# A change to a kernel

A Trainium2 kernel in raw Bass. Each change is traced through the code before it is run; then its result is given, and at the end why.

## The inputs

From the reference program:

~~~python
kernel_name = 'mk_metaformer_d1_conv_nchw256_r4_a75ec5'
_drawn_inputs = setup_inputs
def setup_inputs(seed: int=0):
    np.random.seed(seed)
    _w = jnp.asarray
    def _rec_inputs():
        import jax
        import jax.numpy as jnp
        _gk = jax.random.key(seed)
        x = 7.22e-05 + 1 * jax.random.normal(jax.random.fold_in(_gk, 1), (8, 64, 16, 16), jnp.float32)
        return x
    x = _rec_inputs()
    def _L0_conv_setup():
        import jax, jax.numpy as jnp
        import numpy as np
        key = jax.random.key(seed)
        ks = jax.random.split(key, 7)
        B, C, H, W = (8, 64, 16, 16)
        Ck, Cv, Co = (32, 32, 64)
        s = lambda fan_in: 1.0 / np.sqrt(fan_in)
        return {'x': jax.random.normal(ks[0], (B, C, H, W), dtype=jnp.float32), 'w_kq': jax.random.normal(ks[1], (Ck, C), dtype=jnp.float32) * s(C), 'b_kq': jax.random.normal(ks[2], (Ck,), dtype=jnp.float32) * s(C), 'w_v': jax.random.normal(ks[3], (Cv, C), dtype=jnp.float32) * s(C), 'b_v': jax.random.normal(ks[4], (Cv,), dtype=jnp.float32) * s(C), 'w_o': jax.random.normal(ks[5], (Co, Cv), dtype=jnp.float32) * s(Cv), 'b_o': jax.random.normal(ks[6], (Co,), dtype=jnp.float32) * s(Cv)}
    _L0_conv_all = _L0_conv_setup()
    _L0_conv_in = {k: v for k, v in _L0_conv_all.items() if k in ('w_kq', 'b_kq', 'w_v', 'b_v', 'w_o', 'b_o')}
    del _L0_conv_all
    def _L0_ffn_setup():
        import jax, jax.numpy as jnp
        import numpy as np
        N_EXPERTS = 8
        TOP_K = 2
        key = jax.random.key(seed)
        ks = jax.random.split(key, 5)
        B, T, C, E, H = (8, 512, 64, 8, 682)
        scale = 1.0 / np.sqrt(C)
        return {'x': jax.random.normal(ks[0], (B, T, C), dtype=jnp.float32), 'router_w': jax.random.normal(ks[1], (E, C), dtype=jnp.float32) * scale, 'w1': jax.random.normal(ks[2], (E, H, C), dtype=jnp.float32) * scale, 'w2': jax.random.normal(ks[3], (E, C, H), dtype=jnp.float32) * (1.0 / np.sqrt(H)), 'w3': jax.random.normal(ks[4], (E, H, C), dtype=jnp.float32) * scale}
    _L0_ffn_all = _L0_ffn_setup()
    _L0_ffn_in = {k: v for k, v in _L0_ffn_all.items() if k in ('router_w', 'w1', 'w2', 'w3')}
    del _L0_ffn_all
    return {'x': x, 'L0_conv_w_kq': _L0_conv_in['w_kq'], 'L0_conv_b_kq': _L0_conv_in['b_kq'], 'L0_conv_w_v': _L0_conv_in['w_v'], 'L0_conv_b_v': _L0_conv_in['b_v'], 'L0_conv_w_o': _L0_conv_in['w_o'], 'L0_conv_b_o': _L0_conv_in['b_o'], 'L0_ffn_router_w': _L0_ffn_in['router_w'], 'L0_ffn_w1': _L0_ffn_in['w1'], 'L0_ffn_w2': _L0_ffn_in['w2'], 'L0_ffn_w3': _L0_ffn_in['w3']}
def setup_inputs(seed=0):
    import zlib
    import numpy as np
    out = dict(_drawn_inputs(seed))
    spreads = {}
    factors = {'L0_conv_b_kq': 4.796}
    for name, (base, spread) in spreads.items():
        noise = np.random.default_rng([zlib.crc32(name.encode()), seed]).standard_normal(out[name].shape)
        drawn = base * np.exp(spread * noise) if base else spread * noise
        out[name] = jnp.asarray(drawn.astype(out[name].dtype))
    for name, factor in factors.items():
        out[name] = (out[name] * factor).astype(out[name].dtype)
    return out
~~~

## The kernel

This version passes the check below. Parts that the changes do not touch are left out, as marked.

~~~python
from contextlib import ExitStack
import concourse.bass as bass
from concourse import mybir
F32 = mybir.dt.float32
F32R = mybir.dt.float32r
ALU = mybir.AluOpType
ACT = mybir.ActivationFunctionType
AX = mybir.AxisListType
B, C, N = 8, 64, 256
CK = 32
E, H = 8, 682
P = 128
TILES = B * N // P
BLK = 512
NBLK = B * N // BLK
TPB = BLK // P
BPB = BLK // N
PAIRS = E // 2
CHUNKS = -(-2 * H // P)
SEAM = H // P
SLOTS = SEAM + 1
PW = CHUNKS * P
STEPS = PAIRS * CHUNKS
LAG = 4
# ... lines 25 to 31 stand in the diff
        def sem(name):
            return ctx.enter_context(nc.semaphore(name))
# ... lines 34 to 41 stand in the diff
        w3_raw = sb("w3_raw", [P, 2, PW])
        w2_raw = sb("w2_raw", [P, 2, 2 * SLOTS, C])
# ... lines 44 to 75 stand in the diff
        expo = sb("expo", [P, TILES, E])
        picked = sb("picked", [P, TILES, E])
        gates = sb("gates", [P, TILES, 2, E], F32R)
        gate_stage = sb("gate_stage", [P, TPB, 2 * E])
        gateT = sb("gateT", [2 * E, BLK], F32R)
        act_sb = sb("act_sb", [P, 2, BLK])
        hid = sb("hid", [P, RING, BLK])
        hid_hi = sb("hid_hi", [P, RING, BLK], F32R)
        hid_lo = sb("hid_lo", [P, RING, BLK], F32R)
# ... lines 85 to 90 stand in the diff
        consts_loaded = sem("consts_loaded")
        raw_loaded = [sem("raw_loaded0"), sem("raw_loaded1")]
        stored = sem("stored")
        consts_made = sem("consts_made")
        pool_step = sem("pool_step")
        dve_step = sem("dve_step")
        dve_consts = sem("dve_consts")
# ... lines 98 to 112 stand in the diff
        tn_ready = sem("tn_ready")
        tnT_done = sem("tnT_done")
        hi_ready, lo_ready = sem("t_hi_ready"), sem("t_lo_ready")
        tT_done, tT_copied = sem("tT_done"), sem("tT_copied")
        logits_done, logits_copied = sem("logits_done"), sem("logits_copied")
# ... lines 118 to 127 left out
        gateT_done = sem("gateT_done")
        bank6_read = sem("bank6_read")
        spread_done, spread_copied = sem("spread_done"), sem("spread_copied")
# ... lines 131 to 139 stand in the diff
        def cols(k):
            return slice(BLK * k, BLK * (k + 1))
# ... lines 142 to 158 left out
        def run_blocks(eng, tick):
# ... lines 160 to 164 left out
            for place in range(ROT, STEPS + TAIL):
                tick(NBLK - 1, place, first=False, tail=place >= STEPS)
        block = ctx.enter_context(nc.Block())
        @block.sync
        def _(sp):
# ... lines 170 to 177 stand in the diff
                    sp.dma_start(router_raw[C:P, :], router_t).then_inc(consts_loaded, 16)
            for q in range(PAIRS):
                r = q % 2
                if q >= 2:
                    sp.wait_ge(w_lo_made, 3 * (q - 1))
                for raw, src in ((w1_raw, w1_t), (w3_raw, w3_t)):
                    for half in range(2):
                        sp.dma_start(raw[C * half:C * half + C, r, :], src[:, q, :]).then_inc(raw_loaded[r], 16)
                sp.dma_start(w2_raw[:, r, :, :], w2_t[:, q, :, :]).then_inc(raw_loaded[r], 16)
            with sp.Fori(0, NBLK - 1) as blk:
                sp.wait_ge(bank6_read, blk * 2 + 3)
                sp.dma_start(out[:, bass.ds(blk * BPB, BPB), :],
                             tT[:, bass.ds(blk * BLK, BLK)].rearrange("c (b n) -> c b n", n=N)).then_inc(stored, 16)
            sp.wait_ge(bank6_read, 2 * NBLK)
            sp.dma_start(out[:, BPB * (NBLK - 1):, :],
                         tT[:, cols(NBLK - 1)].rearrange("c (b n) -> c b n", n=N)).then_inc(stored, 16)
            sp.wait_ge(stored, 16 * NBLK)
        @block.gpsimd
# ... lines 196 to 218 stand in the diff
                    nc.gpsimd.tensor_tensor(lo, raw[C:P, r, :], lo.bitcast(F32), ALU.subtract).then_inc(w_lo_made, 1)
                pool.wait_ge(w_hi_made, 3 * q + 3)
                pool.wait_ge(w_lo_made, 3 * q + 2)
# ... lines 222 to 232 stand in the diff
                    return
                n = step_no(base, place)
                pool.wait_ge(hid_hi_made, n + 1)
                if not (first and place < RING):
                    pool.wait_ge(hid_used, n - RING + 1)
                nc.gpsimd.tensor_tensor(hid_lo[:, s % RING, :], hid[:, s % RING, :],
                                        hid_hi[:, s % RING, :].bitcast(F32), ALU.subtract).then_inc(hid_lo_pool, 1)
# ... lines 240 to 255 stand in the diff
                    act.wait_ge(probsT_done, b - 1)
# ... lines 257 to 273 stand in the diff
                nc.scalar.copy(w1_split[:, q, :], w1_raw[:, r, :]).then_inc(w_hi_made, 1)
# ... lines 275 to 295 stand in the diff
                s = place % STEPS
                n = step_no(base, place)
                if not tail:
                    act.wait_ge(h1_done, n + 1)
                    if not (first and place < 2):
                        act.wait_ge(hid_done, n - 1)
                    nc.scalar.activation(act_sb[:, s % 2, :], H1_BANK[s % 2][:], ACT.Silu).then_inc(silu_done, 1)
                if place >= 1 and place <= STEPS or not tail and not (first and place == 0):
# ... lines 304 to 307 left out
                    nc.scalar.copy(hid_hi[:, r, :], hid[:, r, :]).then_inc(hid_hi_made, 1)
                if s in SPREAD_COPY_AT and not tail:
# ... lines 310 to 314 left out
                    nc.scalar.copy(gate_b[:, e % 2, :], bank[7][:]).then_inc(spread_copied, 1)
            run_blocks(act, tick)
        @block.vector
        def _(dve):
            steps = [0]
            def chain(ins):
# ... lines 321 to 420 stand in the diff
            chain(nc.vector.tensor_reduce(top, logits[:], AX.X, ALU.max))
            nc.vector.tensor_tensor(picked[:], logits[:], per_e(top), ALU.subtract).then_inc(shifted, 1)
            other = logits[:].unsqueeze(2).to_broadcast([P, TILES, E, E])
            own = logits[:].unsqueeze(3).to_broadcast([P, TILES, E, E])
            nc.vector.tensor_tensor(cmp_gt, other, own, ALU.is_gt).then_inc(dve_step, 1)
            chain(nc.vector.tensor_tensor(cmp_eq, other, own, ALU.is_equal))
            steps[0] += 1
            dve.wait_ge(dve_step, steps[0])
# ... lines 429 to 435 left out
            nc.vector.tensor_reduce(chosen, picked[:], AX.X, ALU.add).then_inc(dve_step, 1)
# ... lines 437 to 443 left out
            nc.vector.tensor_tensor(gates[:, :, 1, :], picked[:], gates[:, :, 0, :].bitcast(F32),
                                    ALU.subtract).then_inc(gates_ready, 1)
            dve.wait_ge(gates_ready, 1)
            def tick(base, place, first, tail):
# ... lines 448 to 463 left out
                if s == 2 and not tail:
                    dve.wait_ge(gateT_done, base + blk + 1)
                    if not first:
                        dve.wait_ge(spread_done, (base + blk) * E)
                    nc.vector.tensor_copy(gateT[:], bank[6][0:2 * E, :]).then_inc(bank6_read, 1)
# ... lines 469 to 476 left out
                if s in GATE_AT:
                    e, late = GATE_AT[s]
                    of = blk - late
                    if of >= 0 and not (tail and of > 0):
# ... lines 481 to 483 left out
                        if e == 0:
                            if not first:
                                dve.wait_ge(fold_done, base + of)
                            nc.vector.tensor_tensor(acc[:], Y_BANK[e % 2][:], gate_b[:, e % 2, :],
                                                    ALU.mult).then_inc(y_gated, 1)
                        else:
                            nc.vector.tensor_tensor(gated[:], Y_BANK[e % 2][:], gate_b[:, e % 2, :],
                                                    ALU.mult).then_inc(y_gated, 1)
                            dve.wait_ge(y_gated, ee + 1)
                            if e > 1:
                                dve.wait_ge(acc_added, (base + of) * (E - 1) + e - 1)
                            nc.vector.tensor_tensor(acc[:], acc[:], gated[:], ALU.add).then_inc(acc_added, 1)
                if s == RESULT_AT and not first and not (tail and blk == 0):
                    dve.wait_ge(fold_done, base + blk)
                    res = tT[:, bass.ds((base + blk - 1) * BLK, BLK)]
                    nc.vector.tensor_tensor(res, bank[6][0:C, :], res, ALU.add).then_inc(bank6_read, 1)
            run_blocks(dve, tick)
# ... lines 501 to 608 stand in the diff
                q, j = divmod(s, CHUNKS)
                if place < STEPS and j == 0 and (first or base is NBLK - 1 or True):
                    pe.wait_ge(w_hi_made, 3 * (q + 1))
                    pe.wait_ge(w_lo_made, 3 * (q + 1))
                own = bass.ds((base + blk) * BLK, BLK)
                for split, banks, freed, done in ((w1_split, H1_BANK, silu_done, h1_done),
# ... lines 615 to 619 left out
                    nc.tensor.matmul(banks[s % 2][:], w, t_lo[:, own], start=False, stop=True).then_inc(done, 1)
            def down(base, place, first):
# ... lines 622 to 626 left out
                for side, slot in slots:
                    if slot == 0 and not (first and q == 0):
                        pe.wait_ge(y_gated, (base + blk) * E + 2 * q + side - 1)
                    w = w2_split[:, 2 * SLOTS * q + SLOTS * side + slot, :, :]
                    nc.tensor.matmul(Y_BANK[side][:], w, hid_hi[:, s % RING, :], start=(slot == 0), stop=False)
                    ins = nc.tensor.matmul(Y_BANK[side][:], w, hid_lo[:, s % RING, :], start=False,
                                           stop=(slot == SEAM))
                ins.then_inc(hid_used, 1)
            def tick(base, place, first, tail):
# ... lines 636 to 638 left out
                if s == 1 and not tail:
# ... lines 640 to 642 left out
                    for t in range(TPB):
                        ins = nc.tensor.transpose(bank[6][0:2 * E, P * t:P * (t + 1)], gate_stage[:, t, :], ident[:])
                    ins.then_inc(gateT_done, 1)
                if s in SPREAD_AT and not tail:
                    e = SPREAD_AT[s]
                    ee = base * E + blk * E + e
                    if e == 0:
                        pe.wait_ge(bank6_read, 1 if first else (base + blk) * 2)
                    if not (first and e == 0):
                        pe.wait_ge(spread_copied, ee)
                    nc.tensor.matmul(bank[7][:], pick_gate[:, e, :], gateT[:], start=True,
                                     stop=True).then_inc(spread_done, 1)
                if place >= LAG and (not tail or place - LAG < STEPS):
                    down(base, place - LAG, first)
                if s == FOLD_AT and not first and not (tail and blk == 0):
# ... lines 658 to 666 stand in the diff
    from concourse.bass_utils import run_bass_kernel_spmd
    a = {k: np.asarray(v) for k, v in inputs.items()}
    def experts(w):
        w = w.reshape(PAIRS, 2 * H, C).transpose(2, 0, 1)
        return np.concatenate([w, np.zeros((C, PAIRS, PW - 2 * H), w.dtype)], axis=2)
    w2 = np.zeros((PAIRS, 2, SLOTS * P, C), a["L0_ffn_w2"].dtype)
    rows = a["L0_ffn_w2"].transpose(0, 2, 1).reshape(PAIRS, 2, H, C)
    w2[:, 0, 0:H] = rows[:, 0]
    at = H - SEAM * P
# ... lines 676 to 683 stand in the diff
        "w1_t": experts(a["L0_ffn_w1"]),
        "w3_t": experts(a["L0_ffn_w3"]),
        "w2_t": w2.reshape(PAIRS, 2 * SLOTS, P, C).transpose(2, 0, 1, 3),
# ... lines 687 to 694 left out
~~~

## The check

Each version is built for the chip and then run in the instruction-level simulator with its race detector on. The run must end, and the outputs must be finite and agree with the reference within bounds. A version can fail by a data race, a semaphore race, a deadlock, NaN or inf, wrong values, a read of memory that it has not written, or a refusal by the build. The simulator fills memory that was never written with NaN and refuses most reads of bytes that still belong to an earlier tile.

## Change 1, to the kernel above

~~~diff
--- before.py
+++ after.py
@@ -25,7 +25,7 @@
 RING = 4
 ROT = 16
 DVE_LO = [s for s in range(STEPS) if s % 4 == 3]
-def metaformer(nc, x_tok, wk_aug, wv_aug, wo_t, b_o, router_t, w1_t, w3_t, w2_t, out):
+def metaformer(nc, x_tok, wk_t, b_kq, w_v, b_v, wo_t, b_o, router_t, w1_t, w3_t, w2_t, out):
     with ExitStack() as ctx:
         def sb(name, shape, dt=F32):
             return ctx.enter_context(nc.sbuf_tensor(name, shape, dt))
@@ -34,8 +34,8 @@
         bank = [ctx.enter_context(nc.psum_tensor(f"bank{i}", [P, BLK], F32)) for i in range(8)]
         ident = sb("ident", [P, P])
         earlier = sb("earlier", [P, E, E])
-        neg_half = sb("neg_half", [P, TPB])
-        last_row = sb("last_row", [1, C + 1])
+        neg_half = sb("neg_half", [P, TILES])
+        ones_row = sb("ones_row", [1, P])
         pick_gate = sb("pick_gate", [2 * E, E, P], F32R)
         fold = sb("fold", [P, C])
         w1_raw = sb("w1_raw", [P, 2, PW])
@@ -44,32 +44,33 @@
         w1_split = sb("w1_split", [P, PAIRS, PW], F32R)
         w3_split = sb("w3_split", [P, PAIRS, PW], F32R)
         w2_split = sb("w2_split", [P, PAIRS * 2 * SLOTS, 2, C], F32R)
-        wk = sb("wk", [C + 1, CK])
-        wv = sb("wv", [CK, C + 1])
+        wk_raw = sb("wk_raw", [P, CK])
+        wk = sb("wk", [P, CK], F32R)
+        bk = sb("bk", [CK, 1])
+        wv = sb("wv", [CK, 2, C])
+        bv = sb("bv", [CK, 1])
         wo = sb("wo", [CK, C])
         bo = sb("bo", [1, C])
-        wu = sb("wu", [C + 1, C + 1])
+        wu = sb("wu", [P, C], F32R)
         router_raw = sb("router_raw", [P, E])
         router = sb("router", [P, E], F32R)
         x_sb = sb("x_sb", [P, TILES, C])
-        xn = sb("xn", [P, TILES, C])
+        x_bias = sb("x_bias", [P, TILES, C])
         t_sb = sb("t_sb", [P, TILES, C])
         tn = sb("tn", [P, 2, TPB, 2, C])
-        cent = sb("cent", [P, TPB, C])
-        sq = sb("sq", [P, TPB, C])
-        mean = sb("mean", [P, TPB])
-        ssq = sb("ssq", [P, TPB])
+        cent = sb("cent", [P, TILES, C])
+        sq = sb("sq", [P, TILES, C])
+        mean = sb("mean", [P, TILES])
+        ssq = sb("ssq", [P, TILES])
         var = sb("var", [P, 2, TILES])
         rstd = sb("rstd", [P, 2, TILES])
-        xT = sb("xT", [C + 1, 2, BLK])
-        kq = sb("kq", [CK, 2, BLK])
         t_hi = sb("t_hi", [P, NBLK * BLK], F32R)
         t_lo = sb("t_lo", [P, NBLK * BLK], F32R)
         tT = sb("tT", [C, NBLK * BLK])
-        u_sb = sb("u_sb", [P, TILES, C + 1])
+        u_hi = sb("u_hi", [P, TILES, C + 2], F32R)
+        u_lo = sb("u_lo", [P, TILES, C + 2], F32R)
         neg_max = sb("neg_max", [P, B, 2])
-        probs = sb("probs", [P, 2, 2, N])
-        probsT = sb("probsT", [P, 2, 2, N])
+        bias = sb("bias", [P, C])
         inv_sum = sb("inv_sum", [P, B, 2])
         logits = sb("logits", [P, TILES, E])
         small = sb("small", [P, 5, TILES])
@@ -85,6 +86,13 @@
         gate_b = sb("gate_b", [P, 2, BLK])
         gated = sb("gated", [P, BLK])
         acc = sb("acc", [P, BLK])
+        x_hi = t_hi[:].rearrange("p (k n) -> p k n", n=BLK)
+        x_lo = t_lo[:].rearrange("p (k n) -> p k n", n=BLK)
+        probs = act_sb[:].rearrange("p r (i n) -> p r i n", n=N)
+        probsT_hi = hid_hi[:, 0:2, :].rearrange("p r (j n) -> p r j n", n=N)
+        probsT_lo = hid_lo[:, 0:2, :].rearrange("p r (j n) -> p r j n", n=N)
+        kq_hi, kq_lo = hid_hi[0:CK, 2:4, :], hid_lo[0:CK, 2:4, :]
+        xn = hid[:].rearrange("p r (t h c) -> p (r t) h c", h=2, c=C)
         cmp_gt = hid[:, 0:2, :].rearrange("p a (t e f) -> p (a t) e f", e=E, f=E)
         cmp_eq = hid[:, 2:4, :].rearrange("p a (t e f) -> p (a t) e f", e=E, f=E)
         x_loaded = [sem(f"x_loaded{k}") for k in range(NBLK)]
@@ -98,15 +106,16 @@
         var_ready = sem("var_ready")
         rstd_ready = sem("rstd_ready")
         xn_ready = sem("xn_ready")
-        xT_done, xT_copied = sem("xT_done"), sem("xT_copied")
-        kq_done, kq_copied = sem("kq_done"), sem("kq_copied")
-        u_done, u_copied = sem("u_done"), sem("u_copied")
-        wu_done, wu_copied = sem("wu_done"), sem("wu_copied")
+        xT_done, x_hi_ready, x_lo_ready = sem("xT_done"), sem("x_hi_ready"), sem("x_lo_ready")
+        kq_done, kq_hi_ready, kq_lo_ready = sem("kq_done"), sem("kq_hi_ready"), sem("kq_lo_ready")
+        u_done, u_hi_ready, u_lo_ready = sem("u_done"), sem("u_hi_ready"), sem("u_lo_ready")
+        wu_done, bias_done, bias_added = sem("wu_done"), sem("bias_done"), sem("bias_added")
+        bias_copied = sem("bias_copied")
         sim_done = sem("sim_done")
         max_ready = sem("max_ready")
         probs_ready = sem("probs_ready")
         probsT_done = sem("probsT_done")
-        probsT_copied = [sem("probsT_copied_dve"), sem("probsT_copied_act")]
+        probsT_hi_ready, probsT_lo_ready = sem("probsT_hi_ready"), sem("probsT_lo_ready")
         attn_done = sem("attn_done")
         sum_inverted = sem("sum_inverted")
         t_ready = sem("t_ready")
@@ -131,9 +140,10 @@
         y_gated = sem("y_gated")
         acc_added = sem("acc_added")
         fold_done = sem("fold_done")
-        S_BANK, PT_BANK, O_BANK = bank[0:2], bank[2:4], bank[4:6]
+        S_BANK, PT_BANK, O_BANK, U_BANK = bank[0:2], bank[2:4], bank[4], bank[5]
+        T_BANK, K_BANK = bank[6], bank[7]
         H1_BANK, H3_BANK, Y_BANK = bank[0:2], bank[2:4], bank[4:6]
-        CONST_DMAS = 6
+        CONST_DMAS = 10
         RAW_DMAS = 5
         def tiles(k):
             return slice(TPB * k, TPB * (k + 1))
@@ -170,8 +180,12 @@
             for k in range(NBLK):
                 sp.dma_start(x_sb[:, tiles(k), :], x_tok[:, tiles(k), :]).then_inc(x_loaded[k], 16)
                 if k == 0:
-                    sp.dma_start(wk[:], wk_aug).then_inc(consts_loaded, 16)
-                    sp.dma_start(wv[:], wv_aug).then_inc(consts_loaded, 16)
+                    sp.dma_start(wk_raw[0:C, :], wk_t).then_inc(consts_loaded, 16)
+                    sp.dma_start(wk_raw[C:P, :], wk_t).then_inc(consts_loaded, 16)
+                    sp.dma_start(bk[:], b_kq).then_inc(consts_loaded, 16)
+                    sp.dma_start(wv[:, 0, :], w_v).then_inc(consts_loaded, 16)
+                    sp.dma_start(wv[:, 1, :], w_v).then_inc(consts_loaded, 16)
+                    sp.dma_start(bv[:], b_v).then_inc(consts_loaded, 16)
                     sp.dma_start(wo[:], wo_t).then_inc(consts_loaded, 16)
                     sp.dma_start(bo[:], b_o).then_inc(consts_loaded, 16)
                     sp.dma_start(router_raw[0:C, :], router_t).then_inc(consts_loaded, 16)
@@ -196,23 +210,21 @@
         def _(pool):
             nc.gpsimd.memset(ident[:], 0.0).then_inc(pool_step, 1)
             nc.gpsimd.memset(earlier[:], 1.0).then_inc(pool_step, 1)
-            nc.gpsimd.memset(last_row[:], 0.0).then_inc(pool_step, 1)
             nc.gpsimd.memset(neg_half[:], -0.5).then_inc(consts_made, 1)
-            pool.wait_ge(pool_step, 3)
+            pool.wait_ge(pool_step, 2)
             nc.gpsimd.affine_select(out=ident[:], in_=ident[:], compare_op=ALU.not_equal, fill=1.0, base=0,
                                     pattern=[[-1, P]], channel_multiplier=1).then_inc(consts_made, 1)
             nc.gpsimd.affine_select(out=earlier[:], in_=earlier[:], compare_op=ALU.is_gt, fill=0.0, base=0,
                                     pattern=[[1, E], [-1, E]], channel_multiplier=0).then_inc(consts_made, 1)
-            nc.gpsimd.memset(last_row[:, C:C + 1], 1.0).then_inc(consts_made, 1)
-            def inverse_deviation(norm, k):
-                n = norm * TPB + 0
-                pool.wait_ge(var_ready, ORDER.index((norm, k)) + 1)
-                nc.gpsimd.tensor_tensor(rstd[:, norm, tiles(k)], var[:, norm, tiles(k)], neg_half[:, 0:TPB],
+            def inverse_deviation(n, norm, own):
+                pool.wait_ge(var_ready, n + 1)
+                nc.gpsimd.tensor_tensor(rstd[:, norm, own], var[:, norm, own], neg_half[:, own],
                                         ALU.pow).then_inc(rstd_ready, 1)
             def split_low(q):
                 r = q % 2
                 pool.wait_ge(raw_loaded[r], 16 * RAW_DMAS * (q // 2 + 1))
-                pool.wait_ge(rstd_ready, ORDER.index((1, q)) + 1)
+                pool.wait_ge(rstd_ready, 3 + q)
+                pool.wait_ge(bias_added, 1)
                 for i, (raw, split) in enumerate(((w1_raw, w1_split), (w3_raw, w3_split))):
                     pool.wait_ge(w_hi_made, 3 * q + i + 1)
                     lo = split[C:P, q, :]
@@ -222,11 +234,15 @@
                 part = slice(2 * SLOTS * q, 2 * SLOTS * (q + 1))
                 nc.gpsimd.tensor_tensor(w2_split[:, part, 1, :], w2_raw[:, r, :, :],
                                         w2_split[:, part, 0, :].bitcast(F32), ALU.subtract).then_inc(w_lo_made, 1)
-            pool.wait_ge(consts_made, 4)
-            for i, (norm, k) in enumerate(ORDER):
-                inverse_deviation(norm, k)
-                if norm:
-                    split_low(k)
+            pool.wait_ge(consts_made, 3)
+            inverse_deviation(0, 0, tiles(0))
+            inverse_deviation(1, 0, slice(TPB, TILES))
+            pool.wait_ge(bias_copied, 1)
+            nc.gpsimd.tensor_tensor(x_bias[:], x_sb[:], bias[:].unsqueeze(1).to_broadcast([P, TILES, C]),
+                                    ALU.add).then_inc(bias_added, 1)
+            for k in range(NBLK):
+                inverse_deviation(2 + k, 1, tiles(k))
+                split_low(k)
             def tick(base, place, first, tail):
                 s = place % STEPS
                 if s in DVE_LO or tail:
@@ -240,16 +256,19 @@
             run_blocks(pool, tick)
         @block.scalar
         def _(act):
-            def xT_copy(k):
+            def x_high(k):
                 act.wait_ge(xT_done, k + 1)
-                if k >= 2:
-                    act.wait_ge(u_done, k - 1)
-                nc.scalar.copy(xT[0:C, k % 2, :], bank[6][0:C, :]).then_inc(xT_copied, 1)
-            def kq_copy(k):
+                nc.scalar.copy(x_hi[:, k, :], T_BANK[:]).then_inc(x_hi_ready, 1)
+            def kq_high(k):
                 act.wait_ge(kq_done, k + 1)
                 if k >= 2:
                     act.wait_ge(sim_done, BPB * (k - 1))
-                nc.scalar.copy(kq[:, k % 2, :], bank[7][0:CK, :]).then_inc(kq_copied, 1)
+                nc.scalar.activation(kq_hi[:, k % 2, :], K_BANK[0:CK, :], ACT.Identity,
+                                     bias=bk[:]).then_inc(kq_hi_ready, 1)
+            def u_high(k):
+                act.wait_ge(u_done, k + 1)
+                nc.scalar.copy(u_hi[:, tiles(k), 0:C],
+                               U_BANK[:, 0:TPB * C].rearrange("p (t c) -> p t c", c=C)).then_inc(u_hi_ready, 1)
             def exponentials(b):
                 act.wait_ge(max_ready, b + 1)
                 if b >= 2:
@@ -257,17 +276,17 @@
                 for i in range(2):
                     nc.scalar.activation(probs[:, b % 2, i, :], S_BANK[b % 2][:, N * i:N * (i + 1)], ACT.Exp,
                                          bias=neg_max[:, b, i:i + 1]).then_inc(probs_ready, 1)
-            def probsT_copy(b):
+            def probsT_high(b):
                 act.wait_ge(probsT_done, b + 1)
                 if b >= 2:
                     act.wait_ge(attn_done, b - 1)
-                nc.scalar.copy(probsT[:, b % 2, :, :], PT_BANK[b % 2][:]).then_inc(probsT_copied[1], 1)
+                nc.scalar.copy(probsT_hi[:, b % 2, :, :], PT_BANK[b % 2][:]).then_inc(probsT_hi_ready, 1)
             def t_high(k):
                 act.wait_ge(tnT_done, k + 1)
-                nc.scalar.copy(t_hi[:, cols(k)], bank[7][:]).then_inc(hi_ready, 1)
+                nc.scalar.copy(t_hi[:, cols(k)], T_BANK[:]).then_inc(hi_ready, 1)
             def tT_copy(k):
                 act.wait_ge(tT_done, k + 1)
-                nc.scalar.copy(tT[:, cols(k)], bank[6][0:C, :]).then_inc(tT_copied, 1)
+                nc.scalar.copy(tT[:, cols(k)], K_BANK[0:C, :]).then_inc(tT_copied, 1)
             def split_high(q):
                 r = q % 2
                 act.wait_ge(raw_loaded[r], 16 * RAW_DMAS * (q // 2 + 1))
@@ -275,21 +294,26 @@
                 nc.scalar.copy(w3_split[:, q, :], w3_raw[:, r, :]).then_inc(w_hi_made, 1)
                 nc.scalar.copy(w2_split[:, 2 * SLOTS * q:2 * SLOTS * (q + 1), 0, :],
                                w2_raw[:, r, :, :]).then_inc(w_hi_made, 1)
-            xT_copy(0)
-            kq_copy(0)
+            x_high(0)
+            act.wait_ge(consts_loaded, 16 * CONST_DMAS)
+            kq_high(0)
+            u_high(0)
             for k in range(NBLK + 1):
-                if k < NBLK:
-                    exponentials(BPB * k)
-                    exponentials(BPB * k + 1)
-                if k + 1 < NBLK:
-                    xT_copy(k + 1)
-                    kq_copy(k + 1)
+                two = range(BPB * k, BPB * (k + 1)) if k < NBLK else ()
+                for b in two:
+                    exponentials(b)
                 if k >= 1:
                     t_high(k - 1)
                     tT_copy(k - 1)
+                for b in two:
+                    probsT_high(b)
+                if k + 1 < NBLK:
+                    x_high(k + 1)
                 if k < NBLK:
-                    probsT_copy(BPB * k + 1)
                     split_high(k)
+                if k + 1 < NBLK:
+                    kq_high(k + 1)
+                    u_high(k + 1)
             act.wait_ge(shifted, 1)
             nc.scalar.activation(expo[:], picked[:], ACT.Exp).then_inc(exponents, 1)
             def tick(base, place, first, tail):
@@ -321,100 +345,143 @@
                 steps[0] += 1
                 ins.then_inc(dve_step, 1)
                 dve.wait_ge(dve_step, steps[0])
-            def statistics(norm, k, src):
-                chain(nc.vector.tensor_reduce(mean[:], src, AX.X, ALU.add))
-                chain(nc.vector.tensor_scalar(mean[:], mean[:], 1.0 / C, None, ALU.mult))
-                chain(nc.vector.tensor_tensor(cent[:], src, mean[:].unsqueeze(2).to_broadcast([P, TPB, C]),
-                                              ALU.subtract))
-                chain(nc.vector.tensor_tensor(sq[:], cent[:], cent[:], ALU.mult))
-                chain(nc.vector.tensor_reduce(ssq[:], sq[:], AX.X, ALU.add))
-                nc.vector.tensor_scalar(var[:, norm, tiles(k)], ssq[:], 1.0 / C, 1e-5 if norm else 1e-6,
+            def over_channels(v, n):
+                return v.unsqueeze(2).to_broadcast([P, n, C])
+            def statistics(norm, own, src):
+                n = own.stop - own.start
+                chain(nc.vector.tensor_reduce(mean[:, own], src, AX.X, ALU.add))
+                chain(nc.vector.tensor_scalar(mean[:, own], mean[:, own], 1.0 / C, None, ALU.mult))
+                chain(nc.vector.tensor_tensor(cent[:, own, :], src, over_channels(mean[:, own], n), ALU.subtract))
+                chain(nc.vector.tensor_tensor(sq[:, own, :], cent[:, own, :], cent[:, own, :], ALU.mult))
+                chain(nc.vector.tensor_reduce(ssq[:, own], sq[:, own, :], AX.X, ALU.add))
+                nc.vector.tensor_scalar(var[:, norm, own], ssq[:, own], 1.0 / C, 1e-5 if norm else 1e-6,
                                         ALU.mult, ALU.add).then_inc(var_ready, 1)
-            def normalise_x(k):
-                dve.wait_ge(x_loaded[k], 16)
-                statistics(0, k, x_sb[:, tiles(k), :])
-                dve.wait_ge(rstd_ready, ORDER.index((0, k)) + 1)
-                nc.vector.tensor_tensor(xn[:, tiles(k), :], cent[:],
-                                        rstd[:, 0, tiles(k)].unsqueeze(2).to_broadcast([P, TPB, C]),
+            def normalise_x(n, own):
+                dve.wait_ge(rstd_ready, n + 1)
+                both = [P, own.stop - own.start, 2, C]
+                nc.vector.tensor_tensor(xn[:, own, :, :], cent[:, own, :].unsqueeze(2).to_broadcast(both),
+                                        rstd[:, 0, own].unsqueeze(2).unsqueeze(3).to_broadcast(both),
                                         ALU.mult).then_inc(xn_ready, 1)
-                dve.wait_ge(xn_ready, k + 1)
+            def t_statistics(k):
+                dve.wait_ge(t_ready, TPB * (k + 1))
+                if k == 0:
+                    dve.wait_ge(xn_ready, 2)
+                statistics(1, tiles(k), t_sb[:, tiles(k), :])
             def normalise_t(k):
-                dve.wait_ge(t_ready, TPB * (k + 1))
-                statistics(1, k, t_sb[:, tiles(k), :])
-                dve.wait_ge(rstd_ready, ORDER.index((1, k)) + 1)
+                dve.wait_ge(rstd_ready, 3 + k)
                 if k >= 2:
                     dve.wait_ge(tnT_done, k - 1)
-                for half in range(2):
-                    ins = nc.vector.tensor_tensor(tn[:, k % 2, :, half, :], cent[:],
-                                                  rstd[:, 1, tiles(k)].unsqueeze(2).to_broadcast([P, TPB, C]),
-                                                  ALU.mult)
-                    ins.then_inc(tn_ready, 1)
-                dve.wait_ge(tn_ready, 2 * (k + 1))
-            def u_copy(k):
-                dve.wait_ge(u_done, k + 1)
-                nc.vector.tensor_copy(u_sb[:, tiles(k), :],
-                                      bank[6][:, 0:TPB * (C + 1)].rearrange("p (t c) -> p t c", c=C + 1)
-                                      ).then_inc(u_copied, 1)
+                both = [P, TPB, 2, C]
+                nc.vector.tensor_tensor(tn[:, k % 2, :, :, :], cent[:, tiles(k), :].unsqueeze(2).to_broadcast(both),
+                                        rstd[:, 1, tiles(k)].unsqueeze(2).unsqueeze(3).to_broadcast(both),
+                                        ALU.mult).then_inc(tn_ready, 1)
+            def x_low(k):
+                dve.wait_ge(x_hi_ready, k + 1)
+                nc.vector.tensor_tensor(x_lo[:, k, :], T_BANK[:], x_hi[:, k, :].bitcast(F32),
+                                        ALU.subtract).then_inc(x_lo_ready, 1)
+            def kq_low(k):
+                dve.wait_ge(kq_hi_ready, k + 1)
+                if k >= 2:
+                    dve.wait_ge(sim_done, BPB * (k - 1))
+                nc.vector.scalar_tensor_tensor(out=kq_lo[:, k % 2, :], in0=K_BANK[0:CK, :], scalar=bk[:],
+                                               in1=kq_hi[:, k % 2, :].bitcast(F32), op0=ALU.add,
+                                               op1=ALU.subtract).then_inc(kq_lo_ready, 1)
+            def u_low(k):
+                dve.wait_ge(u_hi_ready, k + 1)
+                nc.vector.tensor_tensor(u_lo[:, tiles(k), 0:C],
+                                        U_BANK[:, 0:TPB * C].rearrange("p (t c) -> p t c", c=C),
+                                        u_hi[:, tiles(k), 0:C].bitcast(F32), ALU.subtract).then_inc(u_lo_ready, 1)
             def row_max(b):
                 dve.wait_ge(sim_done, b + 1)
                 nc.vector.tensor_reduce(neg_max[:, b, :], S_BANK[b % 2][:].rearrange("p (i n) -> p i n", n=N),
                                         AX.X, ALU.max, negate=True).then_inc(max_ready, 1)
-            def probsT_copy(b):
-                dve.wait_ge(probsT_done, b + 1)
+            def probsT_low(b):
+                dve.wait_ge(probsT_hi_ready, b + 1)
                 if b >= 2:
                     dve.wait_ge(attn_done, b - 1)
-                nc.vector.tensor_copy(probsT[:, b % 2, :, :], PT_BANK[b % 2][:].rearrange("p (j n) -> p j n", n=N)
-                                      ).then_inc(probsT_copied[0], 1)
+                nc.vector.tensor_tensor(probsT_lo[:, b % 2, :, :], PT_BANK[b % 2][:].rearrange("p (j n) -> p j n", n=N),
+                                        probsT_hi[:, b % 2, :, :].bitcast(F32), ALU.subtract
+                                        ).then_inc(probsT_lo_ready, 1)
             def residual(b):
-                o = O_BANK[b % 2][:, 0:2 * (C + 1)].rearrange("p (i c) -> p i c", c=C + 1)
-                dve.wait_ge(attn_done, b + 1)
+                at = (b % BPB) * 2 * (C + 2)
+                o = O_BANK[:, at:at + 2 * (C + 2)].rearrange("p (i c) -> p i c", c=C + 2)
+                dve.wait_ge(attn_done, BPB * (b // BPB + 1))
+                if b == 0:
+                    dve.wait_ge(bias_added, 1)
                 nc.vector.reciprocal(inv_sum[:, b, :], o[:, :, C]).then_inc(sum_inverted, 1)
                 dve.wait_ge(sum_inverted, b + 1)
                 for i in range(2):
                     nc.vector.scalar_tensor_tensor(out=t_sb[:, 2 * b + i, :], in0=o[:, i, 0:C],
-                                                   scalar=inv_sum[:, b, i:i + 1], in1=x_sb[:, 2 * b + i, :],
+                                                   scalar=inv_sum[:, b, i:i + 1], in1=x_bias[:, 2 * b + i, :],
                                                    op0=ALU.mult, op1=ALU.add).then_inc(t_ready, 1)
             def t_low(k):
                 dve.wait_ge(hi_ready, k + 1)
-                nc.vector.tensor_tensor(t_lo[:, cols(k)], bank[7][:], t_hi[:, cols(k)].bitcast(F32),
+                nc.vector.tensor_tensor(t_lo[:, cols(k)], T_BANK[:], t_hi[:, cols(k)].bitcast(F32),
                                         ALU.subtract).then_inc(lo_ready, 1)
             def logits_copy(k):
                 dve.wait_ge(logits_done, k + 1)
                 nc.vector.tensor_copy(logits[:, tiles(k), :],
-                                      bank[6][:, 0:TPB * E].rearrange("p (t e) -> p t e", e=E)
+                                      K_BANK[:, 0:TPB * E].rearrange("p (t e) -> p t e", e=E)
                                       ).then_inc(logits_copied, 1)
-            nc.vector.memset(xT[C:C + 1, :, :], 1.0).then_inc(dve_consts, 1)
-            normalise_x(0)
-            normalise_x(1)
+            nc.vector.memset(ones_row[:], 1.0).then_inc(dve_consts, 1)
+            nc.vector.memset(u_hi[:, :, C:C + 2].bitcast(F32), 0.0).then_inc(dve_step, 1)
+            nc.vector.memset(u_lo[:, :, C:C + 2].bitcast(F32), 0.0).then_inc(dve_step, 1)
+            steps[0] += 2
+            dve.wait_ge(dve_step, steps[0])
+            nc.vector.memset(u_hi[:, :, C:C + 1].bitcast(F32), 1.0).then_inc(dve_consts, 1)
+            first, others = tiles(0), slice(TPB, TILES)
+            dve.wait_ge(x_loaded[0], 16)
+            statistics(0, first, x_sb[:, first, :])
             dve.wait_ge(consts_loaded, 16 * CONST_DMAS)
-            dve.wait_ge(consts_made, 4)
-            chain(nc.vector.tensor_copy(router[:], router_raw[:]))
-            nc.vector.tensor_tensor(router[C:P, :], router_raw[C:P, :], router[C:P, :].bitcast(F32),
+            for whole, split in ((router_raw[:], router), (wk_raw[:], wk)):
+                chain(nc.vector.tensor_copy(split[:], whole))
+                nc.vector.tensor_tensor(split[C:P, :], whole[C:P, :], split[C:P, :].bitcast(F32),
+                                        ALU.subtract).then_inc(dve_consts, 1)
+            normalise_x(0, first)
+            dve.wait_ge(wu_done, 1)
+            chain(nc.vector.tensor_copy(wu[:], bank[0][:, 0:C]))
+            nc.vector.tensor_tensor(wu[C:P, :], bank[0][C:P, 0:C], wu[C:P, :].bitcast(F32),
                                     ALU.subtract).then_inc(dve_consts, 1)
-            nc.vector.tensor_tensor(pick_gate[:], ident[0:2 * E, 0:E].unsqueeze(2).to_broadcast([2 * E, E, P]),
-                                    ident[0:2 * E, E:2 * E].unsqueeze(2).to_broadcast([2 * E, E, P]),
-                                    ALU.add).then_inc(dve_consts, 1)
-            nc.vector.tensor_tensor(fold[:], ident[:, 0:C], ident[:, C:P], ALU.add).then_inc(dve_consts, 1)
-            dve.wait_ge(wu_done, 1)
-            nc.vector.tensor_copy(wu[:, 0:C], bank[5][0:C + 1, 0:C]).then_inc(wu_copied, 1)
-            nc.vector.tensor_copy(wu[:, C:C + 1], ident[0:C + 1, C:C + 1]).then_inc(wu_copied, 1)
-            u_copy(0)
+            dve.wait_ge(bias_done, 1)
+            nc.vector.tensor_copy(bias[:], bank[1][:, 0:C]).then_inc(bias_copied, 1)
+            x_low(0)
+            for k in range(1, NBLK):
+                dve.wait_ge(x_loaded[k], 16)
+            statistics(0, others, x_sb[:, others, :])
+            kq_low(0)
+            u_low(0)
+            row_max(0)
+            normalise_x(1, others)
+            row_max(1)
             for k in range(NBLK + 1):
-                if k < NBLK:
-                    row_max(BPB * k)
-                    row_max(BPB * k + 1)
-                if k + 1 < NBLK:
-                    u_copy(k + 1)
+                two = range(BPB * k, BPB * (k + 1)) if k < NBLK else ()
                 if k >= 1:
                     t_low(k - 1)
+                if k == 0:
+                    dve.wait_ge(consts_made, 3)
+                    nc.vector.tensor_tensor(pick_gate[:], ident[0:2 * E, 0:E].unsqueeze(2).to_broadcast([2 * E, E, P]),
+                                            ident[0:2 * E, E:2 * E].unsqueeze(2).to_broadcast([2 * E, E, P]),
+                                            ALU.add).then_inc(dve_consts, 1)
+                    nc.vector.tensor_tensor(fold[:], ident[:, 0:C], ident[:, C:P], ALU.add).then_inc(dve_consts, 1)
+                for b in two:
+                    probsT_low(b)
+                if k + 1 < NBLK:
+                    x_low(k + 1)
+                if k >= 1:
                     logits_copy(k - 1)
+                for b in two:
+                    residual(b)
+                if k + 1 < NBLK:
+                    kq_low(k + 1)
+                    u_low(k + 1)
                 if k < NBLK:
-                    probsT_copy(BPB * k)
-                    residual(BPB * k)
-                    residual(BPB * k + 1)
-                    if k + 2 < NBLK:
-                        normalise_x(k + 2)
+                    t_statistics(k)
+                if k + 1 < NBLK:
+                    row_max(BPB * (k + 1))
+                if k < NBLK:
                     normalise_t(k)
+                if k + 1 < NBLK:
+                    row_max(BPB * (k + 1) + 1)
             top, total, chosen, share = (small[:, i, :] for i in range(4))
             per_e = lambda v: v.unsqueeze(2).to_broadcast([P, TILES, E])
             dve.wait_ge(logits_copied, NBLK)
@@ -501,108 +568,123 @@
         @block.tensor
         def _(pe):
             def transpose_x(k):
-                pe.wait_ge(xn_ready, k + 1)
-                if k >= 3:
-                    pe.wait_ge(logits_copied, k - 2)
+                pe.wait_ge(xn_ready, min(k, 1) + 1)
                 if k >= 1:
-                    pe.wait_ge(u_copied, k)
+                    pe.wait_ge(x_lo_ready, k)
+                if k >= 2:
+                    pe.wait_ge(lo_ready, k - 1)
                 for t in range(TPB):
-                    ins = nc.tensor.transpose(bank[6][0:C, P * t:P * (t + 1)], xn[:, TPB * k + t, :], ident[:])
+                    ins = nc.tensor.transpose(T_BANK[:, P * t:P * (t + 1)], xn[:, TPB * k + t, :, :], ident[:])
                 ins.then_inc(xT_done, 1)
             def key_query(k):
-                pe.wait_ge(xT_copied, k + 1)
+                pe.wait_ge(x_hi_ready, k + 1)
                 if k >= 1:
-                    pe.wait_ge(kq_copied, k)
-                if k >= 3:
-                    pe.wait_ge(lo_ready, k - 2)
-                nc.tensor.matmul(bank[7][0:CK, :], wk[:], xT[:, k % 2, :], start=True, stop=True).then_inc(kq_done, 1)
+                    pe.wait_ge(kq_lo_ready, k)
+                if k >= 2:
+                    pe.wait_ge(logits_copied, k - 1)
+                nc.tensor.matmul(K_BANK[0:CK, :], wk[:], x_hi[:, k, :], start=True, stop=False)
+                pe.wait_ge(x_lo_ready, k + 1)
+                nc.tensor.matmul(K_BANK[0:CK, :], wk[:], x_lo[:, k, :], start=False,
+                                 stop=True).then_inc(kq_done, 1)
             def value_out(k):
-                if k == 0:
-                    pe.wait_ge(wu_copied, 2)
-                pe.wait_ge(xT_copied, k + 1)
+                if k >= 1:
+                    pe.wait_ge(u_lo_ready, k)
                 for t in range(TPB):
-                    ins = nc.tensor.matmul(bank[6][:, (C + 1) * t:(C + 1) * (t + 1)], xT[:, k % 2, P * t:P * (t + 1)],
-                                           wu[:], start=True, stop=True)
+                    for part, ends in ((x_hi, (True, False)), (x_lo, (False, True))):
+                        ins = nc.tensor.matmul(U_BANK[:, C * t:C * (t + 1)], part[:, k, P * t:P * (t + 1)],
+                                               wu[:], start=ends[0], stop=ends[1])
                 ins.then_inc(u_done, 1)
             def similarity(b):
                 k, i0 = b // BPB, N * (b % BPB)
-                pe.wait_ge(kq_copied, k + 1)
+                pe.wait_ge(kq_hi_ready, k + 1)
+                pe.wait_ge(kq_lo_ready, k + 1)
                 if b >= 2:
                     pe.wait_ge(probs_ready, 2 * (b - 1))
                 for i in range(2):
-                    ins = nc.tensor.matmul(S_BANK[b % 2][:, N * i:N * (i + 1)],
-                                           kq[:, k % 2, i0 + P * i:i0 + P * (i + 1)], kq[:, k % 2, i0:i0 + N],
-                                           start=True, stop=True)
+                    n = 0
+                    for left in (kq_hi, kq_lo):
+                        for right in (kq_hi, kq_lo):
+                            ins = nc.tensor.matmul(S_BANK[b % 2][:, N * i:N * (i + 1)],
+                                                   left[:, k % 2, i0 + P * i:i0 + P * (i + 1)],
+                                                   right[:, k % 2, i0:i0 + N], start=(n == 0), stop=(n == 3))
+                            n += 1
                 ins.then_inc(sim_done, 1)
             def transpose_probs(b):
                 pe.wait_ge(probs_ready, 2 * (b + 1))
                 if b >= 2:
-                    pe.wait_ge(probsT_copied[b % 2], b // 2)
+                    pe.wait_ge(probsT_lo_ready, b - 1)
                 for i in range(2):
                     for j in range(2):
                         ins = nc.tensor.transpose(PT_BANK[b % 2][:, N * j + P * i:N * j + P * (i + 1)],
                                                   probs[:, b % 2, i, P * j:P * (j + 1)], ident[:])
                 ins.then_inc(probsT_done, 1)
             def attend(b):
-                pe.wait_ge(probsT_copied[b % 2], b // 2 + 1)
-                pe.wait_ge(u_copied, b // BPB + 1)
+                at = (b % BPB) * 2 * (C + 2)
+                pe.wait_ge(probsT_lo_ready, b + 1)
+                pe.wait_ge(u_hi_ready, b // BPB + 1)
+                pe.wait_ge(u_lo_ready, b // BPB + 1)
                 if b >= 2:
-                    pe.wait_ge(t_ready, 2 * (b - 1))
+                    pe.wait_ge(t_ready, TPB * (b // BPB))
                 for i in range(2):
+                    n = 0
                     for j in range(2):
-                        ins = nc.tensor.matmul(O_BANK[b % 2][:, (C + 1) * i:(C + 1) * (i + 1)],
-                                               probsT[:, b % 2, j, P * i:P * (i + 1)], u_sb[:, 2 * b + j, :],
-                                               start=(j == 0), stop=(j == 1))
+                        for left in (probsT_hi, probsT_lo):
+                            for right in (u_hi, u_lo):
+                                ins = nc.tensor.matmul(O_BANK[:, at + (C + 2) * i:at + (C + 2) * (i + 1)],
+                                                       left[:, b % 2, j, P * i:P * (i + 1)], right[:, 2 * b + j, :],
+                                                       start=(n == 0), stop=(n == 7))
+                                n += 1
                 ins.then_inc(attn_done, 1)
             def transpose_t(k):
-                pe.wait_ge(tn_ready, 2 * (k + 1))
-                pe.wait_ge(kq_copied, min(k + 3, NBLK))
-                pe.wait_ge(u_copied, min(k + 3, NBLK))
-                if k >= 1:
-                    pe.wait_ge(lo_ready, k)
-                    pe.wait_ge(logits_copied, k)
+                pe.wait_ge(tn_ready, k + 1)
+                pe.wait_ge(x_lo_ready, min(k + 2, NBLK))
                 for t in range(TPB):
-                    ins = nc.tensor.transpose(bank[7][:, P * t:P * (t + 1)],
-                                              tn[:, k % 2, t, :, :], ident[:])
+                    ins = nc.tensor.transpose(T_BANK[:, P * t:P * (t + 1)], tn[:, k % 2, t, :, :], ident[:])
                 ins.then_inc(tnT_done, 1)
+                pe.wait_ge(kq_lo_ready, min(k + 2, NBLK))
                 for t in range(TPB):
-                    ins = nc.tensor.transpose(bank[6][0:C, P * t:P * (t + 1)], t_sb[:, TPB * k + t, :], ident[:])
+                    ins = nc.tensor.transpose(K_BANK[0:C, P * t:P * (t + 1)], t_sb[:, TPB * k + t, :], ident[:])
                 ins.then_inc(tT_done, 1)
             def route(k):
                 pe.wait_ge(tT_copied, k + 1)
-                pe.wait_ge(hi_ready, k + 1)
                 pe.wait_ge(lo_ready, k + 1)
-                pe.wait_ge(dve_consts, 2)
                 for t in range(TPB):
                     own = slice(BLK * k + P * t, BLK * k + P * (t + 1))
                     for part, ends in ((t_hi, (True, False)), (t_lo, (False, True))):
-                        ins = nc.tensor.matmul(bank[6][:, E * t:E * (t + 1)], part[:, own], router[:],
+                        ins = nc.tensor.matmul(K_BANK[:, E * t:E * (t + 1)], part[:, own], router[:],
                                                start=ends[0], stop=ends[1])
                 ins.then_inc(logits_done, 1)
             pe.wait_ge(consts_loaded, 16 * CONST_DMAS)
-            pe.wait_ge(consts_made, 4)
-            nc.tensor.matmul(bank[5][0:C + 1, 0:C], wv[:], wo[:], start=True, stop=False)
-            nc.tensor.matmul(bank[5][0:C + 1, 0:C], last_row[:], bo[:], start=False, stop=True).then_inc(wu_done, 1)
+            pe.wait_ge(consts_made, 3)
+            pe.wait_ge(dve_consts, 2)
+            nc.tensor.matmul(bank[0][:, 0:C], wv[:], wo[:], start=True,
+                             stop=True).then_inc(wu_done, 1)
+            nc.tensor.matmul(bank[1][:, 0:C], bv[:].to_broadcast([CK, P]), wo[:], start=True, stop=False)
+            nc.tensor.matmul(bank[1][:, 0:C], ones_row[:], bo[:], start=False, stop=True).then_inc(bias_done, 1)
             transpose_x(0)
-            pe.wait_ge(dve_consts, 1)
+            pe.wait_ge(dve_consts, 5)
             key_query(0)
             value_out(0)
+            pe.wait_ge(bias_copied, 1)
+            similarity(0)
+            similarity(1)
             for k in range(NBLK + 1):
-                if k < NBLK:
-                    similarity(BPB * k)
-                    similarity(BPB * k + 1)
+                two = range(BPB * k, BPB * (k + 1)) if k < NBLK else ()
+                if k >= 1:
+                    transpose_t(k - 1)
+                for b in two:
+                    transpose_probs(b)
                 if k + 1 < NBLK:
                     transpose_x(k + 1)
+                if k >= 1:
+                    route(k - 1)
+                for b in two:
+                    attend(b)
+                if k + 1 < NBLK:
                     key_query(k + 1)
                     value_out(k + 1)
-                if k >= 1:
-                    transpose_t(k - 1)
-                    route(k - 1)
-                if k < NBLK:
-                    for b in range(BPB * k, BPB * (k + 1)):
-                        transpose_probs(b)
-                    for b in range(BPB * k, BPB * (k + 1)):
-                        attend(b)
+                    similarity(BPB * (k + 1))
+                    similarity(BPB * (k + 1) + 1)
             def up(base, place, first):
                 blk, s = divmod(place, STEPS)
                 n = step_no(base, place)
@@ -658,9 +740,8 @@
                     pe.wait_ge(acc_added, (base + blk) * (E - 1))
                     pe.wait_ge(bank6_read, (base + blk) * 2 - (1 if tail else 0))
                     nc.tensor.matmul(bank[6][0:C, :], fold[:], acc[:], start=True, stop=True).then_inc(fold_done, 1)
-            pe.wait_ge(dve_consts, 4)
+            pe.wait_ge(dve_consts, 7)
             run_blocks(pe, tick)
-ORDER = [(0, 0), (0, 1)] + [p for k in range(NBLK) for p in ([(0, k + 2)] if k + 2 < NBLK else []) + [(1, k)]]
 def kernel(**inputs):
     import numpy as np
     import concourse.bacc as bacc
@@ -676,8 +757,10 @@
     w2[:, 1, at:at + H] = rows[:, 1]
     arrays = {
         "x_tok": a["x"].reshape(B, C, N // P, P).transpose(3, 0, 2, 1).reshape(P, TILES, C),
-        "wk_aug": np.concatenate([a["L0_conv_w_kq"].T, a["L0_conv_b_kq"][None]], axis=0),
-        "wv_aug": np.concatenate([a["L0_conv_w_v"], a["L0_conv_b_v"][:, None]], axis=1),
+        "wk_t": a["L0_conv_w_kq"].T,
+        "b_kq": a["L0_conv_b_kq"][:, None],
+        "w_v": a["L0_conv_w_v"],
+        "b_v": a["L0_conv_b_v"][:, None],
         "wo_t": a["L0_conv_w_o"].T,
         "b_o": a["L0_conv_b_o"][None],
         "router_t": a["L0_ffn_router_w"].T,
~~~

### Trace

1. Hunks in order.
- Signature: `wk_t, b_kq, w_v, b_v` replace the augmented weights.
- Buffers: `neg_half`, `cent`, `sq`, `mean` and `ssq` grow to TILES; `ones_row`, `wk_raw`, `bk`, `bv`, `x_bias`, `bias`, `u_hi` and `u_lo` are new; `last_row`, `xT`, `kq`, `u_sb`, `xn`, `probs` and `probsT` go.
- Aliases: `x_hi`/`x_lo` on `t_hi`/`t_lo`, `probs` on `act_sb`, `probsT_*` and `kq_*` on `hid_hi`/`hid_lo`, `xn` on `hid`.
- Semaphores are renamed into hi/lo pairs. Banks: O=4, U=5, T=6, K=7. `CONST_DMAS = 10`.
- Sync: new loads. GpSimd: `pool_step` 2, `consts_made` 3, `x_bias`, new `rstd` order.
- ScalarE, VectorE and TensorE: attention in split F32R, with reordered loops. Host arrays change.

2. Constants. The loads are wk twice, bk, wv twice, bv, wo, bo and router twice, which is 10, matching `CONST_DMAS`. `consts_made` receives neg_half and two selects, 3. `dve_consts` receives ones_row 1, the u_hi ones 2, router 3, wk 4, wu 5, pick_gate 6 and fold 7. PE waits 2 before the bias matmul, 5 before `key_query(0)` and 7 before the blocks, so every count matches its reader.

3. Space. About five 4 KiB buffers plus `u_sb` leave. About 12 KiB of `x_bias`, `cent` and `sq` arrives (2 KiB of that replaces old sizes), with 8.4 KiB of `u_hi`/`u_lo`. The total does not grow.

4. Arithmetic. `T_BANK` gets the transpose of xn with two copies of C, so rows 0..63 and 64..127 both hold x. `wk` holds its high part on top and its low part below, so two matmuls with `x_hi` and `x_lo` give all four products. `wv[:]` as lhsT is [32, 128], which duplicates wu the same way. The bias `bv @ wo + bo` is moved to `x_bias`, valid because normalised probabilities sum to one. `u_hi` column C is 1 and `u_lo` column C is 0, so `o[:, :, C]` sums hi and lo probabilities. `kq_low` forms (K + b) − hi, with the one PSUM input `K_BANK`. The values agree.

5. Are the spare columns of `u_hi`/`u_lo` written before `attend`? The two zero memsets increment `dve_step`, VectorE waits for both, then writes the ones with `dve_consts`; PE has waited 5. All 66 columns are covered once `u_hi_ready` and `u_lo_ready` come. Whether the builder objects to an F32R tile filled through `.bitcast(F32)` is not shown; 0 and 1 are exact either way. The step-0 lhsT `bv[:].to_broadcast([CK, P])` is an ordinary free-dimension step of zero; the Trainium skill does not say it is forbidden.

6. Banks 0 and 1 at the start. wu is read from bank 0 and bias from bank 1. `similarity(0)` follows PE waits on `dve_consts` 5 and `bias_copied` 1, both raised after the respective reads. Closed.

7. O_BANK: each batch uses 132 columns, two per bank, 264 of 512. The PSUM page of the Trainium skill states that a starting matmul clears the bits of the whole bank in its quadrants. Does that break an open group? Each (b, i) group runs its eight matmuls to the end before the next starts, so nothing open is cleared. `residual` waits `attn_done` for both batches of the block, so it never reads beside a write. `attend(2)` waits `t_ready` 4 and `attend(6)` waits 12: all earlier residuals.

8. T_BANK. At PE trip k: `transpose_t(k-1)` waits `x_lo_ready` k+1 (min 4), so `x_low(k)` has read. `transpose_x(k+1)` waits `lo_ready` k, so `t_low(k-1)` has read. At trip 4, `route(2)` already waited `lo_ready` 3. Each low step itself waits for the high step on ScalarE, so ScalarE and VectorE do not meet in the bank.

9. K_BANK. `transpose_t(k-1)` waits `kq_lo_ready` k+1; `route` waits `tT_copied`; `key_query(k+1)` waits `logits_copied` k. At trip 4 no `key_query(4)` stands between: `transpose_t(3)` overwrites bank 7 after `route(2)`, and the old `logits_copied` wait is gone. Can `logits_copy(2)` still be reading? `transpose_t(3)` waits `tn_ready` 4. On VectorE, `logits_copy(2)` precedes the residuals, `t_statistics(3)` and `normalise_t(3)`. The VectorE page says a next op does not start until the pipe empties, and the queue is strict FIFO, so that read is finished well before `tn_ready` 4. PE also waits `kq_lo_ready` 4, from an earlier trip. Ordered through VectorE's order and the chained waits, without a direct wait. This is the thinnest link.

10. Aliases. `t_high(k)` overwrites `x_hi[:, k]`: it waits `tnT_done` k+1, on a PE instruction after `key_query(k)` and `value_out(k)`, and matmuls complete in program order. `t_low(k)` follows `hi_ready`. kq slots: k=2 waits `sim_done` 2, so both similarities of block 0 are done. probsT slots: b=2 waits `attn_done` 1. probs slot b=2 waits `probsT_done` 1. `cmp_gt` on hid comes after `x_low(3)`, which follows `xT_done` 4, so xn is no longer read. In the blocks, `hid_hi` and `act_sb` are rewritten after `h1_done`, later than all attention on PE.

11. `cent`: `t_statistics(0)` waits `xn_ready` 2, both normalisations finished; each tile range is rewritten once. `normalise_t(2)` waits `tnT_done` 1 for the `tn` slot. The new broadcast patterns of `normalise_x` and `normalise_t` have three free dimensions, at most [12, 2, 64], which the three-dimensional form takes.

12. Deadlock, first trip. VectorE `statistics(first)` → GpSimd `rstd` 1 → `normalise_x(0)` → PE transpose → `x_high(0)`, `x_low(0)`. PE's earlier wu and bias matmuls need only `dve_consts` 2. The rest of the statistics gives `var_ready` 2, `rstd` 2 and then `bias_added`, before `residual(0)` needs it. `kq_low(0)` and `u_low(0)` precede `row_max(0)`, and PE `similarity(0)` needs just them.

13. Deadlock, middle and last. ScalarE `split_high(2)` needs the third raw load, which waits `w_lo_made` 3: `split_low(0)` needs `rstd` 3 and `split_high(0)`, both earlier. `kq_high(3)` comes after it on ScalarE and no dependency runs backward. `normalise_t(3)` needs `rstd` 6, after `split_low(2)`, whose inputs come at trip 2. Trip 4 only runs `t_high`, `t_low`, `route` and `logits_copy`. No cycle.

14. Entry into the blocks: bank 0..3 readers were awaited through `probs_ready` 16 and `probsT_lo_ready` 8; bank 4 through `tn_ready` 4 after `t_ready` 16; bank 5 through `u_lo_ready` 4; bank 6 through `lo_ready` 4; bank 7 through the gate chain after `logits_copied` 4.

15. Weighing: no fault found. The riskiest access is `transpose_t(3)` into K_BANK after `logits_copy(2)`, closed by `pe.wait_ge(tn_ready, k + 1)` with VectorE's FIFO. Smaller doubts remain about builder rules on the bitcast memsets and the broadcast lhsT. A pass is forecast.

Verdict before the run: it passes the check (chance of passing: 77 in 100).

### Result

The version passed the check.

## Why change 1 passed

A near version failed with a data race:

~~~text
PsumBankConflict: PSUM bank conflict (core 0): DVE READ(bank4) and the earlier PE WRITE(bank4) both use PSUM bank 4, partitions 0-31, and nothing orders them: the earlier instruction is PE instruction #77 and engine DVE is only synchronized with PE instructions through #61.
Prior Instruction I-2479 :  PE Matmult out=[dt.float32@bank4_set+198:[[512, 128], [1, 66]]] in=[dt.float32r@u_lo_set+198:[[1056, 128], [1, 66]], dt.float32r@hid_lo_set+896:[[2048, 128], [1, 128]]] start_tensor_calc=False stop_tensor_calc=True tile_size=(128, 128) tile_position=(0, 0)  update:S[attn_done]++1
[cut]
~~~

From that version to this one:

~~~diff
--- before.py
+++ after.py
@@ -406,5 +406,5 @@
                 at = (b % BPB) * 2 * (C + 2)
                 o = O_BANK[:, at:at + 2 * (C + 2)].rearrange("p (i c) -> p i c", c=C + 2)
-                dve.wait_ge(attn_done, b + 1)
+                dve.wait_ge(attn_done, BPB * (b // BPB + 1))
                 if b == 0:
                     dve.wait_ge(bias_added, 1)
~~~

The weakest place is the new shared output bank. `O_BANK` is now bank 4 alone, and both batches of a block use it at `at = (b % BPB) * 2 * (C + 2)`: columns 0-131 and 132-263. Disjoint columns give no safety. The PSUM page of the Trainium skill says two engines on one bank and quadrant collide whatever the address, and the checker's message applies the same rule.

The near version waited `attn_done, b + 1`, so `residual(0)` could begin after `attend(0)`. The message names a DVE read of bank 4 and PE #77, writing 66 columns at +198. That is 132 + 66, and `u_lo_set+198` is tile 3, so it is the last matmul of `attend(1)`. DVE was synchronized through #61; the gap of 16 is exactly the 2 × 8 matmuls of `attend(1)`. The reader is, likely, `residual(0)`.

`dve.wait_ge(attn_done, BPB * (b // BPB + 1))` makes the wait 2 for batches 0 and 1, so PE has finished the block before VectorE reads. In the other direction, `pe.wait_ge(t_ready, TPB * (b // BPB))` holds the next block's writes until all four residual results are done.

Before the change, `O_BANK[b % 2]` gave neighbouring batches separate banks, so `b + 1` sufficed.

The trace in hindsight. The forecast was right. Step 7 decided it, naming `attn_done` for both batches.

Step 3: "8.4 KiB" is 8,448 bytes, 8.25 KiB. Step 9: "a next op does not start until the pipe empties" omits the page's exception, "A next op that is not held starts earlier"; strict FIFO is what remains. Step 12: "need only `dve_consts` 2" misses `consts_loaded` 160 and `consts_made` 3; "needs just them" is wrong, since `similarity(0)` also waits `kq_hi_ready` and `bias_copied` and not `u_lo_ready`. Step 13: "only runs" omits `transpose_t(3)` and `tT_copy(3)`.

Step 14's bank 7 claim rests partly on left-out lines. The pass settles the bitcast memsets and broadcast lhsT for build and simulator, and step 9's ordering for the checker, not for the chip.

To carry over. When a change merges per-batch PSUM banks into one bank with separate columns, check that each reader waits for every writer of that bank and quadrant, and each later writer for every reader, not just those of its own columns.
